# A change to a kernel

A Trainium2 kernel in raw Bass. Each change is traced through the code before it is run; then its result is given, and at the end why.

## The inputs

From the reference program:

~~~python
kernel_name = 'mk_recurrent_d1_jaxref_r8_135a6a'
_drawn_inputs = setup_inputs
def setup_inputs(seed: int=0):
    np.random.seed(seed)
    _w = jnp.asarray
    def _L0_attn_setup():
        import jax, jax.numpy as jnp
        import numpy as np
        NH = 16
        key = jax.random.key(seed)
        ks = jax.random.split(key, 5)
        B, T, D = (2, 256, 256)
        scale = 0.02
        return {'x': jax.random.normal(ks[0], (B, T, D), dtype=jnp.float32), 'Wq': jax.random.normal(ks[1], (D, D), dtype=jnp.float32) * scale, 'Wk': jax.random.normal(ks[2], (D, D), dtype=jnp.float32) * scale, 'Wv': jax.random.normal(ks[3], (D, D), dtype=jnp.float32) * scale, 'Wo': jax.random.normal(ks[4], (D, D), dtype=jnp.float32) * scale}
    _L0_attn_in = _L0_attn_setup()
    def _L0_ffn_setup():
        import jax, jax.numpy as jnp
        import numpy as np
        DIM = 256
        HID = 704
        ZERO_POINT = 128.0
        def _qlinear(x, wq, scale):
            W = (wq.astype(jnp.float32) - ZERO_POINT) * scale[:, None]
            return jnp.einsum('bsd,hd->bsh', x, W)
        key = jax.random.key(seed)
        ks = jax.random.split(key, 7)
        B, S = (4, 256)
        sg = jax.random.uniform(ks[1], (HID,)) * (0.02 / np.sqrt(DIM)) + 0.0001
        su = jax.random.uniform(ks[3], (HID,)) * (0.02 / np.sqrt(DIM)) + 0.0001
        sd = jax.random.uniform(ks[5], (DIM,)) * (0.02 / np.sqrt(HID)) + 0.0001
        return {'x': jax.random.normal(ks[0], (B, S, DIM), dtype=jnp.float32), 'wq_gate': jax.random.randint(ks[2], (HID, DIM), 0, 32, dtype=jnp.int32), 's_gate': sg, 'wq_up': jax.random.randint(ks[4], (HID, DIM), 0, 32, dtype=jnp.int32), 's_up': su, 'wq_down': jax.random.randint(ks[6], (DIM, HID), 0, 32, dtype=jnp.int32), 's_down': sd}
    _L0_ffn_in = _L0_ffn_setup()
    _d = {'L0_attn_x': _L0_attn_in['x'], 'L0_attn_Wq': _L0_attn_in['Wq'], 'L0_attn_Wk': _L0_attn_in['Wk'], 'L0_attn_Wv': _L0_attn_in['Wv'], 'L0_attn_Wo': _L0_attn_in['Wo'], 'L0_ffn_wq_gate': _L0_ffn_in['wq_gate'], 'L0_ffn_s_gate': _L0_ffn_in['s_gate'], 'L0_ffn_wq_up': _L0_ffn_in['wq_up'], 'L0_ffn_s_up': _L0_ffn_in['s_up'], 'L0_ffn_wq_down': _L0_ffn_in['wq_down'], 'L0_ffn_s_down': _L0_ffn_in['s_down']}
    _x0 = _d['L0_attn_x']
    _d['L0_attn_x'] = jax.random.normal(jax.random.fold_in(jax.random.key(seed), 1), (4, 512, 256), dtype=_x0.dtype)
    del _x0
    return _d
def setup_inputs(seed=0):
    import zlib
    import numpy as np
    out = dict(_drawn_inputs(seed))
    spreads = {}
    factors = {'L0_attn_Wq': 8.0,
     'L0_attn_Wk': 8.0,
     'L0_attn_Wv': 8.0,
     'L0_attn_Wo': 8.0,
     'L0_ffn_s_gate': 8.0,
     'L0_ffn_s_up': 8.0,
     'L0_ffn_s_down': 8.0}
    for name, (base, spread) in spreads.items():
        noise = np.random.default_rng([zlib.crc32(name.encode()), seed]).standard_normal(out[name].shape)
        drawn = base * np.exp(spread * noise) if base else spread * noise
        out[name] = jnp.asarray(drawn.astype(out[name].dtype))
    for name, factor in factors.items():
        out[name] = (out[name] * factor).astype(out[name].dtype)
    return out
~~~

## The kernel

This version passes the check below. Parts that the changes do not touch are left out, as marked.

~~~python
from contextlib import ExitStack
import concourse.bass as bass
from concourse import mybir
ALU = mybir.AluOpType
ACT = mybir.ActivationFunctionType
AX = mybir.AxisListType
F32 = mybir.dt.float32
F32R = mybir.dt.float32r
BF16 = mybir.dt.bfloat16
I32 = mybir.dt.int32
P = 128
B, T, D = 4, 512, 256
NH, HD = 16, 16
HID = 704
KD = D // P
TT = T // P
HT = -(-HID // P)
HIDP = HT * P
GH = 4
# ... lines 20 to 23 left out
ROWC = 3 * HD
KS = ROWC + 2
EPS = 1e-5
ZERO_POINT = 128.0
# ... lines 28 to 31 left out
ST, MX, BZ, RING = 0, 2, 4, 5
FILL = {
    0: [("pv", -1, 10)],
    1: [("pv", -1, 11), ("v", 0, 0), ("v", 0, 1)],
    2: [("zt", -1, 3), ("t", 1, 0), ("t", 1, 1), ("c", 0, 1)],
    3: [("pv", 0, 0), ("qk", 1, 0), ("qk", 1, 1)],
# ... lines 38 to 45 stand in the diff
    12: [("zt", 0, 1), ("c", 0, 3), ("gu", 1, 4)],
    13: [("pv", 0, 6), ("gu", 1, 5)],
    14: [("z2", 0, 0), ("gu", 1, 6)],
    15: [("pv", 0, 7), ("gu", 1, 7)],
    16: [("pv", 0, 8), ("gu", 1, 8)],
    17: [("zt", 0, 2), ("c", 1, 0), ("gu", 1, 9)],
# ... lines 52 to 58 stand in the diff
           ("gu", 0, 8), ("m", 0, 5), ("c", 0, 0), ("gu", 0, 9), ("m", 0, 6), ("m", 0, 7)])
HEAD_MIX = HEAD[6:]
def step_units(b, s):
    late = [("gu", 0, GU_HEAD + s)] if b == 0 and s < 2 else []
    return late + [(kind, b + o, n) for kind, o, n in FILL[s] if 0 <= b + o < B]
def last_hidden_step(b):
    return 1 if b else 3
# ... lines 66 to 72 stand in the diff
    if kk < 2:
        return [(2 * kk + e, 0, 0)]
    if kk < 4:
        return [(2 * (kk - 2) + e, 1, 0), (2 * (kk - 2) + e, 3, 3 * P)]
# ... lines 77 to 82 left out
def build(nc, x, wqkvT, woT, wgT, wuT, wdT, sg, su, sd, out):
    with ExitStack() as ctx:
        def sb(name, shape, dt=F32):
            return ctx.enter_context(nc.sbuf_tensor(name, shape, dt))
        def sem(name):
            return ctx.enter_context(nc.semaphore(name))
        ps = ctx.enter_context(nc.psum_tensor("ps", [P, 8, 512], F32))
# ... lines 90 to 93 left out
        xin = sb("xin", [P, TT, D])
        xr = sb("xr", [P, TT, D])
        xn = sb("xn", [P, TT, D])
# ... lines 97 to 100 left out
        woh = sb("woh", [P, KD, D], F32R)
        wol = sb("wol", [P, KD, D], F32R)
        guh = sb("guh", [P, 2, KD, HIDP], F32R)
        gul = sb("gul", [P, 2, KD, HIDP], F32R)
        wdh = sb("wdh", [P, HT, D], F32R)
        wdl = sb("wdl", [P, HT, D], F32R)
        hh = sb("hh", [P, HT, T], F32R)
        hl = sb("hl", [P, HT, T], F32R)
# ... lines 109 to 112 left out
        zh = sb("zh", [P, 2, T], F32R)
        zl = sb("zl", [P, 2, T], F32R)
        u = sb("u", [P, 2, KD, T])
        fth = sb("fth", [P, T])
        ident = sb("ident", [P, P])
# ... lines 118 to 122 left out
        rz = sb("rz", [P, 16])
        stats = sb("stats", [P, TT, 6])
        mv = sb("mv", [P, TT, 2])
        nw = sb("nw", [P, 4, TT])
# ... lines 127 to 137 stand in the diff
        qk_stored = [sem("qk_stored_q"), sem("qk_stored_k")]
        pack_loaded = [sem("pack_loaded_a"), sem("pack_loaded_b")]
        first_pack = sem("first_pack_loaded")
        c_loaded, res_loaded, out_stored = map(sem, ("c_loaded", "res_loaded", "out_stored"))
        consts, pool_step, ones_set, wl_done = map(sem, ("consts", "pool_step", "ones_set", "wl_done"))
        vt_ones, cn_zero, bz_zero = map(sem, ("vt_ones", "cn_zero", "bz_zero"))
        wh_done, guh_done, woh_done, wdh_done = map(sem, ("wh_done", "guh_done", "woh_done", "wdh_done"))
        gul_done, wol_done, wdl_done, sc_step = map(sem, ("gul_done", "wol_done", "wdl_done", "sc_step"))
        stats_done, ln_step, xn_done, xt_ready, xhi_done, xlo_done = map(
            sem, ("stats_done", "ln_step", "xn_done", "xt_ready", "xhi_done", "xlo_done"))
        qk_ready, qhi_done, qlo_done, v_ready, v_done = map(
            sem, ("qk_ready", "qhi_done", "qlo_done", "v_ready", "v_done"))
        gu_ready, tanh_done, gate_done, up_done, h_done, hhi_done, hlo_done = map(
            sem, ("gu_ready", "tanh_done", "gate_done", "up_done", "h_done", "hhi_done", "hlo_done"))
        f_ready, fth_done, u_done = map(sem, ("f_ready", "fth_done", "u_done"))
        sm_ready, max_done, cn_done, ct_ready, ct_copied = map(
            sem, ("sm_ready", "max_done", "cn_done", "ct_ready", "ct_copied"))
        st_ready, exp_done, mask_done, pv_done, z_copied = map(
# ... lines 156 to 162 stand in the diff
        raw_o = flat[:, n_qkv:n_qkv + n_o]
        raw_gu = flat[:, n_qkv + n_o:n_qkv + n_o + n_gu]
        raw_d = zbuf[:].rearrange("p a n -> p (a n)")
        xr2 = xr[:].rearrange("p (a i) d -> p a (i d)", a=2)
        first_stage = [(pt[:, 0, :], pt[:, 1, :]), (xr2[:, 0, :], xr2[:, 1, :]), (u[:, 1, 0, :], u[:, 1, 1, :]),
                       (pt[:, 2, :], hl[:, HT - 1, :].bitcast(F32))]
# ... lines 169 to 174 left out
        def _(sp):
            sp.dma_start(xin[:, 0:2, :], x[0, 0:2 * P].rearrange("(i p) d -> p i d", p=P)).then_inc(x0_loaded[0], 16)
            sp.dma_start(raw_qkv[:, 0:3 * D], wqkvT[0:P]).then_inc(wqkv_loaded, 16)
            g4 = raw_gu.bitcast(I32).rearrange("p (w k n) -> p w k n", w=2, k=KD)
            sp.dma_start(g4[:, 0], wgT.rearrange("(k p) n -> p k n", p=P)).then_inc(gu_loaded[0], 16)
# ... lines 180 to 193 stand in the diff
                sp.wait_ge(xn_done, TT * b)
                sp.dma_start(xin[:], x[b].rearrange("(i p) d -> p i d", p=P)).then_inc(x_loaded, 16)
            def load_residual(b):
                if b:
                    sp.wait_ge(out_stored, 32 * b)
                sp.dma_start(xr[:], x[b].rearrange("(i p) d -> p i d", p=P)).then_inc(res_loaded, 16)
            def store_qk(b, c):
                half, w = c // 2, c % 2
                sp.wait_ge(qlo_done, 4 * b + c + 1)
                if b >= 2:
                    sp.wait_ge(pack_loaded[half], 128 * (b - 1))
                for s in range(2):
                    sp.dma_start(qk_dram[b % 2, w, half, :, s], stage(b, c)[s]).then_inc(qk_stored[w], 16)
            def stack(b, half, w, cols=slice(0, 4), loaded=None):
                loaded = loaded or pack_loaded[half]
                sp.wait_ge(qk_stored[w], 32 * (2 * b + half + 1))
                n = 2 * b + half - 3
                if n >= 0 and w == 0:
                    sp.wait_ge(st_ready, 10 * (n + 1))
                buf, both, again = ((qp, 0, 2 * HD), (kp, HD, 0))[w]
                for r in range(2):
                    src = qk_dram[b % 2, w, half, r::2][cols]
                    sp.dma_start(buf[64 * r + both:64 * r + both + 2 * HD, place(b, half), cols].bitcast(F32),
                                 src.rearrange("a s d n -> (s d) a n")).then_inc(loaded, 16)
                    sp.dma_start(buf[64 * r + again:64 * r + again + HD, place(b, half), cols].bitcast(F32),
                                 src[:, 0].rearrange("a d n -> d a n")).then_inc(loaded, 16)
            def c_rows(b, g):
                sp.wait_ge(ct_copied, NG * b + g + 1)
                for r in range(2):
                    a = 2 * (g % 2)
                    sp.dma_start(qp[64 * r + ROWC:64 * r + KS, place(b, g // 2), a:a + 2, :].bitcast(F32),
                                 ctr[16 * r:16 * r + 16, :].bitcast(F32)).then_inc(c_loaded, 16)
            def store_out(b, n):
                sp.wait_ge(out_done, 2 * b + n + 1)
                sp.dma_start(out[b].rearrange("(i p) d -> p i d", p=P)[:, 2 * n:2 * n + 2, :],
                             xr[:, 2 * n:2 * n + 2, :]).then_inc(out_stored, 16)
            load_x(1)
            store_qk(0, 0)
            store_qk(0, 1)
            stack(0, 0, 0, slice(0, 2), first_pack)
            stack(0, 0, 1, slice(0, 2), first_pack)
            stack(0, 0, 0, slice(2, 4))
            stack(0, 0, 1, slice(2, 4))
# ... lines 237 to 241 left out
            for b in range(B):
                if b + 2 < B:
# ... lines 244 to 247 left out
                if b + 1 < B:
# ... lines 249 to 267 left out
            sp.wait_ge(out_stored, 32 * B)
        @block.tensor
        def _(pe):
            def split3(dst, lh, ll, rh, rl, start, stop):
                nc.tensor.matmul(dst, lh, rh, start=start, stop=False)
                nc.tensor.matmul(dst, lh, rl, start=False, stop=False)
                return nc.tensor.matmul(dst, ll, rh, start=False, stop=stop)
            def take(unit):
                kind, b, n = BEFORE.get(unit, ("", 0, 0))
                if kind == "v":
                    pe.wait_ge(v_done, 2 * b + n + 1)
                elif kind == "t":
                    pe.wait_ge(xlo_done, KD * b + n + 1)
                elif kind == "qk":
                    pe.wait_ge(qlo_done, 4 * b + n + 1)
                elif kind == "gu" and n % 2 == 0:
                    pe.wait_ge(gate_done, HT * b + n // 2 + 1)
                elif kind == "gu":
                    pe.wait_ge(up_done, HT * b + n // 2 + 1)
                elif kind == "dn":
                    pe.wait_ge(u_done, KD * b + n + 1)
                elif kind == "c":
                    pe.wait_ge(ct_copied, NG * b + n + 1)
                elif kind == "zt":
                    pe.wait_ge(zn_done, NG * b + n + 1)
                elif kind == "z2":
# ... lines 294 to 301 stand in the diff
                if k == 0:
                    pe.wait_ge(xn_done, TT * (b + 1))
                for i in range(TT):
                    mm = nc.tensor.transpose(ps[:, bank, i * P:(i + 1) * P], xn[:, i, k * P:(k + 1) * P], ident[:])
                mm.then_inc(xt_ready, 1)
            def project_qk(b, c):
                bank = take(("qk", b, c))
# ... lines 309 to 313 left out
                col = (c % 2) * D + (c // 2) * P
                for k in range(KD):
                    mm = split3(ps[:, bank, :], wh[:, k, col:col + P], wl[:, k, col:col + P],
                                xh[:, k, :], xl[:, k, :], k == 0, k == KD - 1)
                mm.then_inc(qk_ready, 1)
            def project_v(b, n):
                bank = take(("v", b, n))
                if b == 0 and n == 0:
                    pe.wait_ge(wl_done, 2)
                for i in (2 * n, 2 * n + 1):
                    for k in range(KD):
                        rows = slice(i * P, (i + 1) * P)
                        mm = split3(ps[:, bank, (i % 2) * D:(i % 2 + 1) * D], xh[:, k, rows], xl[:, k, rows],
                                    wh[:, k, 2 * D:], wl[:, k, 2 * D:], k == 0, k == KD - 1)
                mm.then_inc(v_ready, 1)
            def gate_up(b, n):
                m, w = n // 2, n % 2
                bank = take(("gu", b, n))
                if b == 0 and m == 0:
                    pe.wait_ge(guh_done, w + 1)
                    pe.wait_ge(gul_done, w + 1)
                cols = slice(m * P, (m + 1) * P)
                for k in range(KD):
# ... lines 337 to 352 stand in the diff
                half, n = g // 2, STEPS * b + m
                if n == 0:
                    pe.wait_ge(first_pack, 128)
                elif kk == 0 and (g % 2 == 0 or n == 5):
# ... lines 357 to 366 left out
                for z in range(len(both[0])):
                    for e in range(2):
                        a, j, c = both[e][z]
                        i = TT - 1 - j
                        w, part, col = (i + 1) * P, slice(64 * e, 64 * e + ROWC), 2 * (g % 2) + a // 2
                        nc.tensor.matmul(ps[:, base + e, c:c + w], qp[part, place(b, half), col, i * P:(i + 1) * P],
                                         kp[part, place(b, half), col, 0:w], start=(z == 0), stop=False)
                for r in range(2):
                    for e in range(2):
                        part = slice(64 * e, 64 * e + 64)
                        bank = ps[:, base + e, :]
# ... lines 378 to 383 left out
                        mm = nc.tensor.matmul(dst, rows2[part, r, :], tri, start=False, stop=(r == 1))
                mm.then_inc(sm_ready, 1)
            def transpose_c(b, g):
                bank = take(("c", b, g))
                pe.wait_ge(cn_done, 2 * (NG * b + g + 1))
                nc.tensor.transpose(ps[:, bank, 0:P], cn[:], ident[:]).then_inc(ct_ready, 1)
            def scores(b, s):
# ... lines 391 to 400 left out
                for z in range(len(both[0])):
                    for e in range(2):
                        a, j, c = both[e][z]
                        part, col = slice(64 * e, 64 * e + KS), 2 * (g % 2) + a // 2
                        mm = nc.tensor.matmul(ps[:, ST + e, c:c + T - j * P],
                                              kp[part, place(b, half), col, j * P:(j + 1) * P],
                                              qp[part, place(b, half), col, j * P:], start=True, stop=True)
                mm.then_inc(st_ready, 1)
            def values(b, n):
                g, part = divmod(n, 3)
# ... lines 411 to 418 left out
                pe.wait_ge(mask_done, STEPS * b + 5 * g + PV_PAIRS[part])
                for j in PV_TILES[part]:
                    for a in range(GH):
                        k, c = SLOT_OF[a, j]
                        mm = nc.tensor.matmul(ps[32 * a:32 * a + HD + 1, BZ, j * P:], vt[:, j, GH * g + a, :],
                                              pt[:, k, c:c + T - j * P], start=(j == 0), stop=(j == 2))
                mm.then_inc(pv_done, 1)
            def transpose_z(b, g):
                bank = take(("zt", b, g))
                pe.wait_ge(z_copied, NG * b + g + 1)
                for i in range(TT):
                    mm = nc.tensor.transpose(ps[:, bank, i * P:(i + 1) * P], zs[:, i * P:(i + 1) * P], ident[:])
                mm.then_inc(zt_ready, 1)
            def transpose_back(b, half):
                bank = take(("z2", b, half))
                pe.wait_ge(zn_done, NG * b + 2 * half + 2)
# ... lines 435 to 460 stand in the diff
                elif kind == "m":
                    maxima(b, n)
                elif kind == "v":
                    project_v(b, n)
                elif kind == "t":
                    transpose_x(b, n)
                elif kind == "qk":
                    project_qk(b, n)
                elif kind == "gu":
                    gate_up(b, n)
                elif kind == "dn":
                    down(b, n)
                elif kind == "c":
                    transpose_c(b, n)
                elif kind == "zt":
                    transpose_z(b, n)
                elif kind == "z2":
# ... lines 478 to 485 stand in the diff
            for c in range(4):
                project_qk(0, c)
            for kind, b, n in HEAD_MIX:
                unit(kind, b, n)
            for b in range(B):
                for s in range(STEPS):
                    scores(b, s)
                    if STEPS * b + s + LEAD < STEPS * B:
                        maxima(*divmod(STEPS * b + s + LEAD, STEPS))
                    for kind, of, n in step_units(b, s):
                        unit(kind, of, n)
            for kind, of, n in tail_units():
                unit(kind, of, n)
        @block.scalar
        def _(act_e):
            act_e.dma_start(xin[:, 2:4, :], x[0, 2 * P:].rearrange("(i p) d -> p i d", p=P)
                            ).then_inc(x0_loaded[1], 16)
            act_e.dma_start(raw_qkv[:, 3 * D:], wqkvT[P:]).then_inc(wqkv_loaded, 16)
            def split_x(b, k):
                act_e.wait_ge(xt_ready, KD * b + k + 1)
                if k == 0 and b:
                    act_e.wait_ge(gu_ready, 2 * HT * b)
                    act_e.wait_ge(v_ready, 2 * b)
                nc.scalar.copy(xh[:, k, :], ps[:, BANK["t", b, k], :]).then_inc(xhi_done, 1)
            def chunk_hi(b, c):
# ... lines 511 to 517 left out
                if b and c == 0:
                    act_e.wait_ge(hlo_done, HT * b)
                if b and c >= 2:
                    act_e.wait_ge(qk_stored[c % 2], 32 * (2 * b + 1))
                nc.scalar.copy(stage(b, c)[0].bitcast(F32R), ps[:, BANK["qk", b, c], :]).then_inc(qhi_done, 1)
# ... lines 523 to 529 left out
            def gate_tanh(b, m):
                act_e.wait_ge(gu_ready, 2 * (HT * b + m) + 1)
                if m < 2 and b:
                    act_e.wait_ge(qk_stored[m % 2], 64 * (b + 1))
                elif m >= 2:
                    act_e.wait_ge(hlo_done, HT * b + m - 1)
                if b == 0 and m == 0:
                    act_e.wait_ge(sc_step, 1)
                nc.scalar.activation(hid[:, m % 2, 0, :], ps[:, BANK["gu", b, 2 * m], :], ACT.Tanh,
                                     scale=hsg[:, m:m + 1]).then_inc(tanh_done, 1)
            def up_copy(b, m):
                act_e.wait_ge(gu_ready, 2 * (HT * b + m) + 2)
                if b == 0 and m == 0:
                    act_e.wait_ge(sc_step, 2)
                nc.scalar.activation(hid[:, m % 2, 1, :], ps[:, BANK["gu", b, 2 * m + 1], :], ACT.Copy,
                                     scale=sgt[:, 2, m:m + 1]).then_inc(up_done, 1)
            def hidden_hi(b, m):
                act_e.wait_ge(h_done, HT * b + m + 1)
                if m == 0 and b:
                    act_e.wait_ge(f_ready, KD * b)
                nc.scalar.copy(hh[:, m, :], hid[:, m % 2, 0, :]).then_inc(hhi_done, 1)
            def ffn_tanh(b, d):
# ... lines 552 to 561 stand in the diff
                if n:
                    act_e.wait_ge(c_loaded, 32 * n)
                nc.scalar.copy(ctr[:], ps[0:32, BANK["c", b, g], 0:P]).then_inc(ct_copied, 1)
            def copy_z(b, g):
# ... lines 566 to 569 left out
                else:
                    act_e.wait_ge(wdh_done, 1)
                    act_e.wait_ge(wdl_done, 1)
                nc.scalar.copy(zs, ps[:, BZ, :]).then_inc(z_copied, 1)
            def z_hi(b, half):
                act_e.wait_ge(z2_ready, 2 * b + half + 1)
                if half == 0 and b:
                    act_e.wait_ge(o_ready, KD * b)
                nc.scalar.copy(zh[:, half, :], ps[:, BANK["z2", b, half], :]).then_inc(zhi_done, 1)
# ... lines 579 to 587 left out
            def unit(kind, b, n):
                if kind == "pv" and n % 3 == 2:
                    copy_z(b, n // 3)
                elif kind == "v":
                    copy_v(b, n)
                elif kind == "t":
                    split_x(b, n)
                elif kind == "qk":
                    chunk_hi(b, n)
                elif kind == "gu" and n % 2 == 0:
                    gate_tanh(b, n // 2)
                    if n:
                        hidden_hi(b, n // 2 - 1)
                elif kind == "gu":
                    up_copy(b, n // 2)
                elif kind == "dn":
                    ffn_tanh(b, n)
                elif kind == "c":
                    copy_c(b, n)
                elif kind == "z2":
                    z_hi(b, n)
            act_e.wait_ge(wqkv_loaded, 32)
            nc.scalar.copy(wh[:].rearrange("p k n -> p (k n)"), raw_qkv).then_inc(wh_done, 1)
            def split_gu_hi(w):
                act_e.wait_ge(gu_loaded[w], 16)
                nc.scalar.activation(guh[:, w].rearrange("p k n -> p (k n)"),
                                     raw_gu[:, w * KD * HIDP:(w + 1) * KD * HIDP].bitcast(I32), ACT.Copy,
                                     bias=-ZERO_POINT).then_inc(guh_done, 1)
# ... lines 616 to 618 left out
            split_gu_hi(1)
            for c in range(4):
                chunk_hi(0, c)
            for kind, b, n in HEAD_MIX:
# ... lines 623 to 633 stand in the diff
            for b in range(B):
                for s in range(STEPS):
                    exps(b, s)
                    if s == last_hidden_step(b):
                        hidden_hi(b, HT - 1)
                    for kind, of, n in step_units(b, s):
                        unit(kind, of, n)
            for kind, of, n in tail_units():
                unit(kind, of, n)
        @block.gpsimd
        def _(pool):
            nc.gpsimd.memset(ident[:], 0.0).then_inc(pool_step, 1)
            nc.gpsimd.memset(rows2[:], 0.0).then_inc(pool_step, 1)
            nc.gpsimd.memset(tri2[:, 0, :], NEG).then_inc(pool_step, 1)
            nc.gpsimd.memset(tri2[:, 1, 0:64], 0.0).then_inc(pool_step, 1)
            nc.gpsimd.memset(tri2[:, 1, 64:P], NEG).then_inc(pool_step, 1)
            nc.gpsimd.memset(u[0:8].rearrange("p a k n -> p (a k n)")[:, 0:3 * T], 1.0).then_inc(ones_set, 1)
            pool.wait_ge(pool_step, 5)
            nc.gpsimd.affine_select(out=ident[:], in_=ident[:], compare_op=ALU.not_equal, fill=1.0, base=0,
                                    pattern=[[-1, P]], channel_multiplier=1).then_inc(consts, 1)
            diag = [(rows2[:, 0, 0:64], tri2[:, 0, 0:64]), (rows2[:, 1, 64:P], tri2[:, 1, 64:P])]
            for one, low in diag:
                nc.gpsimd.affine_select(out=one, in_=one, compare_op=ALU.not_equal, fill=1.0, base=0,
                                        pattern=[[-1, 64]], channel_multiplier=1).then_inc(pool_step, 1)
                nc.gpsimd.affine_select(out=low, in_=low, compare_op=ALU.is_gt, fill=0.0, base=64,
                                        pattern=[[1, 64]], channel_multiplier=-1).then_inc(pool_step, 1)
            pool.wait_ge(pool_step, 9)
            for n, (one, low) in enumerate(diag):
                nc.gpsimd.affine_select(out=one, in_=one, compare_op=ALU.not_equal, fill=1.0, base=-64,
                                        pattern=[[-1, 64]], channel_multiplier=1).then_inc(pool_step, 1)
                nc.gpsimd.affine_select(out=low[0:64], in_=low[0:64], compare_op=ALU.is_gt, fill=0.0, base=0,
# ... lines 665 to 670 stand in the diff
                pool.wait_ge(up_done, HT * b + m + 1)
                nc.gpsimd.tensor_tensor(a, a, hid[:, m % 2, 1, :], ALU.mult).then_inc(h_done, 1)
            def hidden_lo(b, m):
                pool.wait_ge(hhi_done, HT * b + m + 1)
                if b == 0 and m == HT - 1:
# ... lines 676 to 681 stand in the diff
                both = pt[:, 2 * kk:2 * kk + 2, :]
                if kk < 2:
                    parts = [both[:, :, 0:P]]
                elif kk < 4:
# ... lines 686 to 688 left out
                for diag in parts:
                    mm = nc.gpsimd.affine_select(out=diag, in_=diag, compare_op=ALU.is_ge, fill=0.0, base=0,
                                                 pattern=[[0, diag.shape[1]], [1, P]], channel_multiplier=-1)
                mm.then_inc(mask_done, 1)
            def unit(kind, b, n):
                if kind == "gu" and n % 2:
# ... lines 695 to 700 stand in the diff
                for s in range(STEPS):
                    mask(b, s)
                    if s == last_hidden_step(b):
# ... lines 704 to 709 stand in the diff
            nc.vector.memset(cn[:], 0.0).then_inc(cn_zero, 1)
            nc.vector.memset(ps[:, BZ, :], 0.0).then_inc(bz_zero, 1)
            def statistics(b, i):
                if b == 0:
                    dve.wait_ge(x0_loaded[i // 2], 16)
                elif i == 0:
                    dve.wait_ge(x_loaded, 16 * b)
# ... lines 717 to 724 left out
            def variance(b):
# ... lines 726 to 728 left out
                ln(nc.vector.tensor_scalar(v, mv[:, :, 1], EPS, None, ALU.add))
            def first_root():
                ln(nc.vector.tensor_scalar(nwi[:, 0, :], v.bitcast(I32), 1, None, ALU.logical_shift_right))
                ln(nc.vector.tensor_scalar(y.bitcast(I32), nwi[:, 0, :], -1.0, MAGIC, ALU.mult, ALU.add))
# ... lines 733 to 736 left out
            def normalise(b, i):
                if i == 0 and b:
                    dve.wait_ge(xt_ready, KD * b)
                nc.vector.tensor_scalar(xn[:, i, :], xin[:, i, :], mv[:, i, 0:1], nw[:, 1, i:i + 1],
                                        ALU.subtract, ALU.mult).then_inc(xn_done, 1)
            def split_x(b, k):
                dve.wait_ge(xhi_done, KD * b + k + 1)
                nc.vector.tensor_tensor(xl[:, k, :], ps[:, BANK["t", b, k], :], xh[:, k, :].bitcast(F32),
                                        ALU.subtract).then_inc(xlo_done, 1)
            def chunk_lo(b, c):
# ... lines 747 to 750 left out
                nc.vector.tensor_tensor(lo.bitcast(F32R), ps[:, BANK["qk", b, c], :], hi,
                                        ALU.subtract).then_inc(qlo_done, 1)
            def gate(b, m):
                a = hid[:, m % 2, 0, :]
                dve.wait_ge(tanh_done, HT * b + m + 1)
                nc.vector.scalar_tensor_tensor(a, a, 1.0, ps[:, BANK["gu", b, 2 * m], :], ALU.add, ALU.mult
                                               ).then_inc(gate_done, 1)
            def maxima(b, m):
# ... lines 759 to 766 left out
                if kk < 2:
                    mm = nc.vector.tensor_reduce(mg[:, :, kk, 3], both, AX.X, ALU.max, negate=True)
                elif kk < 4:
                    nc.vector.tensor_reduce(mg[:, :, kk - 2, 2], both[:, :, 0:3 * P], AX.X, ALU.max, negate=True)
                    mm = nc.vector.tensor_reduce(mg[:, :, kk - 2, 0], both[:, :, 3 * P:], AX.X, ALU.max, negate=True)
                else:
                    mm = nc.vector.tensor_reduce(mg[:, :, :, 1], both.rearrange("p e (a n) -> p e a n", a=2),
                                                 AX.X, ALU.max, negate=True)
                mm.then_inc(max_done, 1)
                if kk == 4:
                    shift(b, g)
            def shift(b, g):
# ... lines 779 to 788 left out
                nc.vector.tensor_tensor(parts[:, :, 1, :], mg, parts[:, :, 0, :], ALU.subtract).then_inc(cn_done, 1)
            def norm_z(b, g):
                n = NG * b + g
                dve.wait_ge(zt_ready, n + 1)
                src = ps[:, BANK["zt", b, g], :].rearrange("p (i a e) -> p i a e", i=TT, a=GH)
# ... lines 794 to 801 left out
                nc.vector.tensor_tensor(dst, src[:, :, :, 0:HD],
                                        r4.rearrange("p i (a o) -> p i a o", o=1).to_broadcast([P, TT, GH, HD]),
                                        ALU.mult).then_inc(zn_done, 1)
            def z_lo(b, half):
                dve.wait_ge(zhi_done, 2 * b + half + 1)
                nc.vector.tensor_tensor(zl[:, half, :], ps[:, BANK["z2", b, half], :], zh[:, half, :].bitcast(F32),
                                        ALU.subtract).then_inc(zlo_done, 1)
            def gate_f(b, d):
                dve.wait_ge(fth_done, KD * b + d + 1)
# ... lines 811 to 831 stand in the diff
                elif kind == "m":
                    maxima(b, n)
                elif kind == "qk":
                    chunk_lo(b, n)
                elif kind == "gu" and n % 2 == 0:
                    gate(b, n // 2)
                elif kind == "dn":
                    gate_f(b, n)
                elif kind == "zt":
                    norm_z(b, n)
                elif kind == "z2":
# ... lines 843 to 849 stand in the diff
            variance(0)
            first_root()
            for _ in range(NEWTON):
                newton()
# ... lines 854 to 857 left out
            def split_qkv_lo(cols):
                nc.vector.tensor_tensor(wl[:, :, cols], raw3[:, :, cols], wh[:, :, cols].bitcast(F32),
                                        ALU.subtract).then_inc(wl_done, 1)
            split_qkv_lo(slice(0, 2 * D))
            def split_gu_lo(w):
                dve.wait_ge(guh_done, w + 1)
                nc.vector.scalar_tensor_tensor(gul[:, w].rearrange("p k n -> p (k n)"),
                                               raw_gu[:, w * KD * HIDP:(w + 1) * KD * HIDP].bitcast(I32), -ZERO_POINT,
                                               guh[:, w].rearrange("p k n -> p (k n)").bitcast(F32),
                                               ALU.add, ALU.subtract).then_inc(gul_done, 1)
            for k in range(KD):
                split_x(0, k)
            split_qkv_lo(slice(2 * D, 3 * D))
            split_gu_lo(0)
# ... lines 872 to 882 stand in the diff
            statistics(1, 2)
            statistics(1, 3)
            chunk_lo(0, 3)
            for kind, b, n in HEAD_MIX:
                unit(kind, b, n)
                if (kind, n) == ("gu", 0):
                    variance(1)
                    first_root()
                if kind == "gu" and 1 <= n < 1 + NEWTON:
# ... lines 892 to 905 stand in the diff
                for s in range(STEPS):
                    if STEPS * b + s + LEAD < STEPS * B:
                        maxima(*divmod(STEPS * b + s + LEAD, STEPS))
                    for kind, of, n in step_units(b, s):
                        unit(kind, of, n)
                    if b + 2 < B:
# ... lines 912 to 920 left out
            for kind, of, n in tail_units():
                unit(kind, of, n)
# ... lines 923 to 946 left out
~~~

## The check

Each version is built for the chip and then run in the instruction-level simulator with its race detector on. The run must end, and the outputs must be finite and agree with the reference within bounds. A version can fail by a data race, a semaphore race, a deadlock, NaN or inf, wrong values, a read of memory that it has not written, or a refusal by the build. The simulator fills memory that was never written with NaN and refuses most reads of bytes that still belong to an earlier tile. The race detector takes semaphore waits and drains, with what follows from them, as order. Queue order serves between TensorE's matmuls and transposes, except in the row-tile case below; on another engine it does not order a compute instruction's write after an earlier compute instruction's read, whatever the distance. It also counts as data races, when nothing orders them, two engines on one PSUM bank and 32-partition quadrant, reads included; two matmuls from different row tiles of one tiling mode into one bank and quadrant; and two Pool instructions in which different Q7 cores both read or both write the same 16 partitions, the cores being counted from each operand's start partition. A wait on an engine's compute instruction covers its earlier compute instructions. Most reads of SBUF or PSUM bytes last written under another tensor's name are refused, padding included.

## Change 1, to the kernel above

~~~diff
--- before.py
+++ after.py
@@ -38,8 +38,8 @@
     4: [("z2", -1, 1), ("dn", 0, 0)],
     5: [("pv", 0, 1), ("qk", 1, 2), ("o", -1, 0)],
     6: [("pv", 0, 2), ("qk", 1, 3), ("o", -1, 1)],
-    7: [("zt", 0, 0), ("c", 0, 2), ("dn", 0, 1)],
-    8: [("pv", 0, 3), ("y", -1, 0), ("y", -1, 1), ("gu", 1, 0)],
+    7: [("zt", 0, 0), ("c", 0, 2), ("dn", 0, 1), ("r", -1, 0)],
+    8: [("pv", 0, 3), ("r", -1, 1), ("gu", 1, 0)],
     9: [("gu", 1, 1)],
     10: [("pv", 0, 4), ("gu", 1, 2)],
     11: [("pv", 0, 5), ("gu", 1, 3)],
@@ -52,7 +52,7 @@
     18: [("pv", 0, 9), ("gu", 1, 10)],
     19: [("gu", 1, 11)],
 }
-TAIL = [("pv", 0, 10), ("pv", 0, 11), ("zt", 0, 3), ("z2", 0, 1), ("o", 0, 0), ("o", 0, 1), ("y", 0, 0), ("y", 0, 1)]
+TAIL = [("pv", 0, 10), ("pv", 0, 11), ("zt", 0, 3), ("z2", 0, 1), ("o", 0, 0), ("r", 0, 0), ("o", 0, 1), ("r", 0, 1)]
 GU_HEAD = 10
 HEAD = ([("t", 0, 0), ("t", 0, 1)] + [("qk", 0, c) for c in range(4)] + [("gu", 0, n) for n in range(5)]
         + [("m", 0, 0), ("m", 0, 1), ("gu", 0, 5), ("m", 0, 2), ("gu", 0, 6), ("m", 0, 3), ("gu", 0, 7), ("m", 0, 4),
@@ -66,7 +66,7 @@
 def tail_units():
     return [(kind, B - 1 + o, n) for kind, o, n in TAIL]
 IN_RING = [u for u in HEAD + [u for b in range(B) for s in range(STEPS) for u in step_units(b, s)] + tail_units()
-           if u[0] not in ("pv", "m")]
+           if u[0] not in ("pv", "m", "r")]
 BANK = {u: RING + n % 3 for n, u in enumerate(IN_RING)}
 BEFORE = {u: IN_RING[n - 3] for n, u in enumerate(IN_RING) if n >= 3}
 def pair_blocks(kk, e):
@@ -127,11 +127,10 @@
         nwi = sb("nwi", [P, 2, TT], I32)
         sgt = sb("sgt", [P, 3, HT])
         hsg = sb("hsg", [P, HT])
-        sdt = sb("sdt", [P, KD])
-        hsd = sb("hsd", [P, KD])
+        sdb = sb("sdb", [P, D])
         qk_dram = nc.dram_tensor("qk_scratch", [2, 2, 2, 8, 2, HD, T], F32, kind="Internal").ap()
-        x_loaded, wqkv_loaded, wo_loaded, wd_loaded = map(
-            sem, ("x_loaded", "wqkv_loaded", "wo_loaded", "wd_loaded"))
+        x_loaded, wqkv_loaded, wo_loaded, wd_loaded, wd_scaled = map(
+            sem, ("x_loaded", "wqkv_loaded", "wo_loaded", "wd_loaded", "wd_scaled"))
         x0_loaded = [sem("x0_loaded_a"), sem("x0_loaded_b")]
         gu_loaded = [sem("g_loaded"), sem("u_loaded")]
         sc_loaded, kp_ones = map(sem, ("sc_loaded", "kp_ones"))
@@ -156,7 +155,7 @@
             sem, ("st_ready", "exp_done", "mask_done", "pv_done", "z_copied"))
         zt_ready, rz_done, zn_done, z2_ready, zhi_done, zlo_done = map(
             sem, ("zt_ready", "rz_done", "zn_done", "z2_ready", "zhi_done", "zlo_done"))
-        o_ready, fin_done, y_ready, out_done = map(sem, ("o_ready", "fin_done", "y_ready", "out_done"))
+        o_ready, fin_done, out_done = map(sem, ("o_ready", "fin_done", "out_done"))
         flat = pt[:].rearrange("p s n -> p (s n)")
         n_qkv, n_o, n_gu = KD * 3 * D, KD * D, 2 * KD * HIDP
         raw_qkv = flat[:, 0:n_qkv]
@@ -180,14 +179,13 @@
             sp.dma_start(g4[:, 1], wuT.rearrange("(k p) n -> p k n", p=P)).then_inc(gu_loaded[1], 16)
             sp.dma_start(sgt[:, 0, :], sg).then_inc(sc_loaded, 16)
             sp.dma_start(sgt[:, 1, :], su).then_inc(sc_loaded, 16)
-            for k in range(KD):
-                sp.dma_start(sdt[:, k:k + 1], sd[k * P:(k + 1) * P].rearrange("(p o) -> p o", o=1)).then_inc(sc_loaded, 16)
             sp.wait_ge(ones_set, 1)
             for r in range(2):
                 sp.dma_start(kp[64 * r + ROWC:64 * r + KS].rearrange("p s a n -> p (s a n)").bitcast(F32),
                              u[0:8].rearrange("p a k n -> p (a k n)")[:, 0:3 * T]).then_inc(kp_ones, 16)
             sp.dma_start(raw_d.bitcast(I32).rearrange("p (m n) -> p m n", m=HT),
                          wdT.rearrange("(m p) n -> p m n", p=P)).then_inc(wd_loaded, 16)
+            sp.dma_start(sdb[:], sd.partition_broadcast(P)).then_inc(wd_loaded, 16)
             sp.dma_start(raw_o.rearrange("p (k n) -> p k n", k=KD),
                          woT.rearrange("(k p) n -> p k n", p=P)).then_inc(wo_loaded, 16)
             def load_x(b):
@@ -294,8 +292,6 @@
                     pe.wait_ge(zlo_done, 2 * b + n + 1)
                 elif kind == "o":
                     pe.wait_ge(fin_done, KD * b + n + 1)
-                elif kind == "y":
-                    pe.wait_ge(out_done, 2 * b + n + 1)
                 return BANK[unit]
             def transpose_x(b, k):
                 bank = take(("t", b, k))
@@ -337,16 +333,17 @@
                     mm = split3(ps[:, bank, :], guh[:, w, k, cols], gul[:, w, k, cols],
                                 xh[:, k, :], xl[:, k, :], k == 0, k == KD - 1)
                 mm.then_inc(gu_ready, 1)
-            def down(b, d):
-                bank = take(("dn", b, d))
+            def down(b, n):
+                bank = take(("dn", b, n))
                 pe.wait_ge(hlo_done, HT * (b + 1))
                 if b == 0:
                     pe.wait_ge(wdh_done, 1)
                     pe.wait_ge(wdl_done, 1)
-                cols = slice(d * P, (d + 1) * P)
-                for m in range(HT):
-                    mm = split3(ps[:, bank, :], wdh[:, m, cols], wdl[:, m, cols], hh[:, m, :], hl[:, m, :],
-                                m == 0, m == HT - 1)
+                for i in (2 * n, 2 * n + 1):
+                    rows = slice(i * P, (i + 1) * P)
+                    for m in range(HT):
+                        mm = split3(ps[:, bank, (i % 2) * D:(i % 2 + 1) * D], hh[:, m, rows], hl[:, m, rows],
+                                    wdh[:, m, :], wdl[:, m, :], m == 0, m == HT - 1)
                 mm.then_inc(f_ready, 1)
             def maxima(b, m):
                 g, kk = divmod(m, 5)
@@ -435,26 +432,19 @@
                 for i in range(TT):
                     mm = nc.tensor.transpose(ps[:, bank, i * P:(i + 1) * P], zn[:, i, half * P:(half + 1) * P], ident[:])
                 mm.then_inc(z2_ready, 1)
-            def project_out(b, d):
-                bank = take(("o", b, d))
-                if d == 0:
+            def project_out(b, n):
+                bank = take(("o", b, n))
+                if n == 0:
                     pe.wait_ge(zlo_done, 2 * (b + 1))
                     if b == 0:
                         pe.wait_ge(woh_done, 1)
                         pe.wait_ge(wol_done, 1)
-                cols = slice(d * P, (d + 1) * P)
-                for k in range(KD):
-                    mm = split3(ps[:, bank, :], woh[:, k, cols], wol[:, k, cols], zh[:, k, :], zl[:, k, :],
-                                k == 0, k == KD - 1)
+                for i in (2 * n, 2 * n + 1):
+                    rows = slice(i * P, (i + 1) * P)
+                    for k in range(KD):
+                        mm = split3(ps[:, bank, (i % 2) * D:(i % 2 + 1) * D], zh[:, k, rows], zl[:, k, rows],
+                                    woh[:, k, :], wol[:, k, :], k == 0, k == KD - 1)
                 mm.then_inc(o_ready, 1)
-            def transpose_y(b, n):
-                bank = take(("y", b, n))
-                pe.wait_ge(fin_done, KD * (b + 1))
-                for i in (2 * n, 2 * n + 1):
-                    for d in range(KD):
-                        at = (i % 2) * D + d * P
-                        mm = nc.tensor.transpose(ps[:, bank, at:at + P], u[:, b % 2, d, i * P:(i + 1) * P], ident[:])
-                mm.then_inc(y_ready, 1)
             def unit(kind, b, n):
                 if kind == "pv":
                     values(b, n)
@@ -478,8 +468,6 @@
                     transpose_back(b, n)
                 elif kind == "o":
                     project_out(b, n)
-                else:
-                    transpose_y(b, n)
             pe.wait_ge(consts, 1)
             for k in range(KD):
                 transpose_x(0, k)
@@ -552,10 +540,7 @@
                 act_e.wait_ge(f_ready, KD * b + d + 1)
                 if d or b:
                     act_e.wait_ge(u_done, KD * b + d)
-                if b == 0 and d == 0:
-                    act_e.wait_ge(sc_step, 3)
-                nc.scalar.activation(fth[:], ps[:, BANK["dn", b, d], :], ACT.Tanh, scale=hsd[:, d:d + 1]
-                                     ).then_inc(fth_done, 1)
+                nc.scalar.activation(fth[:], ps[:, BANK["dn", b, d], :], ACT.Tanh, scale=0.5).then_inc(fth_done, 1)
             def copy_c(b, g):
                 n = NG * b + g
                 act_e.wait_ge(ct_ready, n + 1)
@@ -623,11 +608,11 @@
                 unit(kind, b, n)
                 if (kind, n) == ("gu", 2):
                     act_e.wait_ge(wo_loaded, 16)
-                    nc.scalar.copy(woh[:].rearrange("p k n -> p (k n)"), raw_o).then_inc(woh_done, 1)
+                    nc.scalar.activation(woh[:].rearrange("p k n -> p (k n)"), raw_o, ACT.Copy, scale=0.5
+                                         ).then_inc(woh_done, 1)
                 if (kind, n) == ("gu", 3):
-                    act_e.wait_ge(wd_loaded, 16)
-                    nc.scalar.activation(wdh[:].rearrange("p m n -> p (m n)"), raw_d.bitcast(I32), ACT.Copy,
-                                         bias=-ZERO_POINT).then_inc(wdh_done, 1)
+                    act_e.wait_ge(wd_scaled, 1)
+                    nc.scalar.copy(wdh[:].rearrange("p m n -> p (m n)"), raw_d).then_inc(wdh_done, 1)
             act_e.wait_ge(wl_done, 2)
             act_e.wait_ge(gul_done, 2)
             act_e.wait_ge(wol_done, 1)
@@ -665,6 +650,12 @@
                                         pattern=[[1, 64]], channel_multiplier=-1).then_inc(pool_step, 1)
             pool.wait_ge(pool_step, 13)
             nc.gpsimd.nop().then_inc(consts, 1)
+            pool.wait_ge(wd_loaded, 32)
+            nc.gpsimd.tensor_scalar(raw_d, raw_d.bitcast(I32), -ZERO_POINT, None, ALU.add).then_inc(pool_step, 1)
+            pool.wait_ge(pool_step, 14)
+            raw_d3 = raw_d.rearrange("p (m n) -> p m n", m=HT)
+            nc.gpsimd.tensor_tensor(raw_d3, raw_d3, sdb[:].rearrange("p (o n) -> p o n", o=1).to_broadcast([P, HT, D]),
+                                    ALU.mult).then_inc(wd_scaled, 1)
             def hidden(b, m):
                 a = hid[:, m % 2, 0, :]
                 pool.wait_ge(gate_done, HT * b + m + 1)
@@ -676,6 +667,14 @@
                     pool.wait_ge(qk_stored[1], 64)
                 nc.gpsimd.tensor_tensor(hl[:, m, :], hid[:, m % 2, 0, :], hh[:, m, :].bitcast(F32),
                                         ALU.subtract).then_inc(hlo_done, 1)
+            def residual(b, n):
+                if (b, n) == (B - 1, 1):
+                    return
+                pool.wait_ge(fin_done, KD * b + n + 1)
+                if n == 0:
+                    pool.wait_ge(res_loaded, 16 * (b + 1))
+                part = xr[:, 2 * n:2 * n + 2, :].rearrange("p i d -> p (i d)")
+                nc.gpsimd.tensor_tensor(part, u[:, b % 2, n, :], part, ALU.add).then_inc(out_done, 1)
             def mask(b, s):
                 kk = s % 5
                 pool.wait_ge(exp_done, STEPS * b + s + 1)
@@ -695,6 +694,8 @@
                     hidden(b, n // 2)
                 elif kind == "gu" and n:
                     hidden_lo(b, n // 2 - 1)
+                elif kind == "r":
+                    residual(b, n)
             for kind, b, n in HEAD_MIX:
                 unit(kind, b, n)
             for b in range(B):
@@ -704,6 +705,8 @@
                         hidden_lo(b, HT - 1)
                     for kind, of, n in step_units(b, s):
                         unit(kind, of, n)
+            for kind, of, n in tail_units():
+                unit(kind, of, n)
         @block.vector
         def _(dve):
             nc.vector.memset(vt[:, :, :, HD:HD + 1], 1.0).then_inc(vt_ones, 1)
@@ -811,21 +814,20 @@
                 if d == 0 and b == 0:
                     dve.wait_ge(kp_ones, 32)
                 if d == 0 and b >= 2:
-                    dve.wait_ge(y_ready, 2 * (b - 1))
+                    dve.wait_ge(out_done, 2 * (b - 1))
                 nc.vector.scalar_tensor_tensor(u[:, b % 2, d, :], fth[:], 1.0, ps[:, BANK["dn", b, d], :],
                                                ALU.add, ALU.mult).then_inc(u_done, 1)
-            def finish(b, d):
-                dve.wait_ge(o_ready, KD * b + d + 1)
-                ud = u[:, b % 2, d, :]
-                nc.vector.scalar_tensor_tensor(ud, ps[:, BANK["o", b, d], :], hsd[:, d:d + 1], ud,
-                                               ALU.mult, ALU.mult).then_inc(fin_done, 1)
+            def finish(b, n):
+                dve.wait_ge(o_ready, KD * b + n + 1)
+                un = u[:, b % 2, n, :]
+                nc.vector.tensor_tensor(un, ps[:, BANK["o", b, n], :], un, ALU.mult).then_inc(fin_done, 1)
             def residual(b, n):
-                dve.wait_ge(y_ready, 2 * b + n + 1)
-                if n == 0:
-                    dve.wait_ge(res_loaded, 16 * (b + 1))
-                part = xr[:, 2 * n:2 * n + 2, :]
-                nc.vector.tensor_tensor(part, ps[:, BANK["y", b, n], :].rearrange("p (i d) -> p i d", i=2), part,
-                                        ALU.add).then_inc(out_done, 1)
+                if (b, n) != (B - 1, 1):
+                    return
+                dve.wait_ge(fin_done, KD * b + n + 1)
+                dve.wait_ge(res_loaded, 16 * (b + 1))
+                part = xr[:, 2 * n:2 * n + 2, :].rearrange("p i d -> p (i d)")
+                nc.vector.tensor_tensor(part, u[:, b % 2, n, :], part, ALU.add).then_inc(out_done, 1)
             def unit(kind, b, n):
                 if kind == "t":
                     split_x(b, n)
@@ -843,7 +845,7 @@
                     z_lo(b, n)
                 elif kind == "o":
                     finish(b, n)
-                elif kind == "y":
+                elif kind == "r":
                     residual(b, n)
             for i in range(TT):
                 statistics(0, i)
@@ -872,11 +874,10 @@
             chunk_lo(0, 0)
             split_gu_lo(1)
             chunk_lo(0, 1)
-            dve.wait_ge(sc_loaded, 64)
+            dve.wait_ge(sc_loaded, 32)
             nc.vector.tensor_scalar(hsg[:], sgt[:, 0, :], 0.5, None, ALU.mult).then_inc(sc_step, 1)
             dve.wait_ge(sc_step, 1)
             nc.vector.tensor_tensor(sgt[:, 2, :], hsg[:], sgt[:, 1, :], ALU.mult).then_inc(sc_step, 1)
-            nc.vector.tensor_scalar(hsd[:], sdt[:], 0.5, None, ALU.mult).then_inc(sc_step, 1)
             statistics(1, 0)
             statistics(1, 1)
             chunk_lo(0, 2)
@@ -892,14 +893,14 @@
                     newton()
                 if (kind, n) == ("gu", 3):
                     dve.wait_ge(woh_done, 1)
-                    nc.vector.tensor_tensor(wol[:].rearrange("p k n -> p (k n)"), raw_o,
-                                            woh[:].rearrange("p k n -> p (k n)").bitcast(F32),
-                                            ALU.subtract).then_inc(wol_done, 1)
+                    nc.vector.scalar_tensor_tensor(wol[:].rearrange("p k n -> p (k n)"), raw_o, 0.5,
+                                                   woh[:].rearrange("p k n -> p (k n)").bitcast(F32),
+                                                   ALU.mult, ALU.subtract).then_inc(wol_done, 1)
                 if (kind, n) == ("gu", 4):
                     dve.wait_ge(wdh_done, 1)
-                    nc.vector.scalar_tensor_tensor(wdl[:].rearrange("p m n -> p (m n)"), raw_d.bitcast(I32),
-                                                   -ZERO_POINT, wdh[:].rearrange("p m n -> p (m n)").bitcast(F32),
-                                                   ALU.add, ALU.subtract).then_inc(wdl_done, 1)
+                    nc.vector.tensor_tensor(wdl[:].rearrange("p m n -> p (m n)"), raw_d,
+                                            wdh[:].rearrange("p m n -> p (m n)").bitcast(F32),
+                                            ALU.subtract).then_inc(wdl_done, 1)
             for i in range(TT):
                 normalise(1, i)
             for b in range(B):
~~~

### Trace

1. The hunks, in order.
 - `FILL`, `TAIL`: `("y", …)` becomes `("r", …)`, at steps 7 and 8 and in the tail.
 - `IN_RING`: "r" is excluded, so `BANK` and `BEFORE` are renumbered over banks 5, 6, 7.
 - `sdt`, `hsd` go; `sdb` [128, 256] arrives; `wd_scaled` is added and `y_ready` removed.
 - SP: the `sd` slice loads go; `sd.partition_broadcast(P)` counts on `wd_loaded`.
 - PE: `down` and `project_out` emit tokens on partitions; `transpose_y` and its `take` branch go.
 - ACT: tanh scale is 0.5; `woh` is halved; `wdh` is copied after `wd_scaled`.
 - Pool: converts and scales `raw_d`; gains `residual`, "r" and a tail loop.
 - DVE: `gate_f` waits on `out_done`; `finish` multiplies without a scale; `residual` runs only for (3, 1); `sc_loaded` 64 becomes 32; `wol` and `wdl` change form.

2. Ring. Does any unit lose its release wait? Kinds left in the ring are t, qk, gu, v, c, zt, z2, dn, o, each with a branch in `take`. In a middle batch, steps 7 to 10 give zt(b,0), c(b,2), dn(b,1), gu(b+1,0), gu(b+1,1), gu(b+1,2). gu(b+1,0) therefore waits on zt(b,0)'s `zn_done`, the next on `ct_copied`, the third on `u_done`. Those consumers stand earlier in their queues, so nothing circular appears. In the tail, zt(3,3), z2(3,1), o(3,0), o(3,1): o(3,1) waits on `zn_done` of zt(3,3). No "r" reaches `take`, as PE's `unit` has no branch for it.

3. Weight preparation. `raw_d` spans `zbuf`, 6*256 = 1536 words. SP's two DMAs bring `wd_loaded` to 32, and Pool waits for exactly 32, the full total. Pool's `pool_step` stands at 5 + 4 + 4 = 13; the in-place `tensor_scalar` makes 14, and `pool.wait_ge(pool_step, 14)` stands before the multiply. Both start at partition 0, so each Q7 core keeps its own partitions. Operands are SBUF only, legal for Pool. ACT reads `raw_d` after `wd_scaled`, DVE after `wdh_done`. `zs` is written only after `wdh_done` and `wdl_done`. SP has no wait but `ones_set` ahead of these loads, and Pool raises that early, so Pool's wait is satisfiable.

4. Arithmetic. Formerly the result was o * 0.5*sd * (tanh(0.5*sd*f)+1) * f. Now the scale is inside f: `wdh + wdl` holds (wq-128)*sd, u = (tanh(0.5*f)+1)*f, and o carries 0.5 through `woh` and `wol = 0.5*raw_o - woh`. The product is the same.
 With `lhsT` = `hh[:, m, rows]` [128,128] and `rhs` = `wdh[:, m, :]` [128,256], the output is tokens by D in half a bank. For n = 1, i = 2 fills columns 0:256 and i = 3 fills 256:512; `part` is `xr[:, 2:4]` flattened as (i d), which matches.

5. Two groups per bank: does the second `start=True` spoil the first? The Trainium skill (PSUM page) says `first_mm` clears bits, not data, over the bank. Group i even has ended before i odd starts, and nothing accumulates onto it later. Closed by the order of the `for i` loop.

6. Scales. `hsg` and `sgt[:, 2]` make `sc_step` 1 and 2; printed waits ask 1 and 2, and the wait for 3 left with `hsd`. `sc_loaded` receives two DMAs, 32, and DVE waits for 32.

7. `u` reuse. Can `gate_f(2,0)` overwrite u[:,0] while Pool still reads it? It waits `out_done` ≥ 2*(2-1) = 2, both residuals of batch 0. Those lie in batch 1 at steps 7 and 8, ahead of batch 2 step 4, so there is no deadlock. For b = 3 the wait is 4. DVE's `finish` rereads its own u; `o_ready` follows PE `take`s that waited `u_done` long before.

8. Pool residual. r(b,0) waits `fin_done` 2b+1 and `res_loaded` 16(b+1); r(b,1) waits 2b+2. Each adds u to its own half of `xr` and increments `out_done`. The SP lines that call `load_residual` are left out, so its placement cannot be followed. `load_residual(b)` itself waits `out_stored` ≥ 32*b, all stores of earlier batches.

9. Who increments `out_done`? Pool does for (0,0) to (3,0), seven times; Pool returns early at `(b, n) == (B - 1, 1)`. DVE does once, for (3,1). The readers are `gate_f` (2 and 4) and `store_out`, with `sp.wait_ge(out_done, 2 * b + n + 1)`.
 For b ≤ 2: can DVE's increment arrive early? It follows `res_loaded` ≥ 64, hence `load_residual(3)`, hence `out_stored` ≥ 96, hence all six earlier stores. Closed for those waits and for `gate_f`.

10. For b = 3, n = 0, SP waits for 7. Before it the count is 6. Two increments remain: Pool's (3,0) and DVE's (3,1). Is DVE's ordered after Pool's? DVE's tail runs `finish(3,0)`, skips r(3,0), runs `finish(3,1)` after `o_ready` 8, waits `fin_done` 8 and `res_loaded` 64, then adds and increments. On PE, `project_out(3,1)` waits through `take` for `zn_done` only, and `zlo_done` is asked at n = 0. None of these depends on Pool's add. Pool starts after `fin_done` 7 and needs nothing from DVE's add.
 So 7 can be reached as 6 + Pool or as 6 + DVE. In the second case SP stores `xr[:, 0:2, :]` while Pool may still be writing it. Before the change one engine, DVE, made both increments in sequence, so 7 could mean only (3,0).

11. Could timing rescue it? Pool has a head start of one output projection and one multiply, so the values would probably come out right. The check does not count timing as order, and no wait or drain orders the two here. The call of `store_out(3, 0)` itself is left out, but half 0 of the last batch must be stored and the helper's count for it is 7. Were half 1 stored first, SP would already hold 8 and the ambiguity would close; the natural order is 0 then 1.

12. Ranking. The weight path, ring, layout and reuse of `u` close. The one fault is the `out_done` wait at 7, which increments from two unordered engines can meet, at the end of the run. The unordered store of `xr` is its consequence, so a semaphore race is the forecast ahead of a data race.

Verdict before the run: it fails with a semaphore race (chance of passing: 13 in 100).

### Result

The version failed with a semaphore race.

~~~text
SemaphoreRace: DVE (I-4539) increments semaphore 173:out_done from 7 to 8 and is not ordered after SP (I-289)'s wait for it >= 7, which can be met by Pool (I-3834) (incremented it to 7) and also by this update: on hardware the wait may pass after either.
~~~

## Trying a fix

Step 10 found this: SP's `out_done` wait for 7 is `store_out(3, 0)`, Pool's increment to 7 is (3,0), and DVE's 7 to 8 is (3,1). DVE needs a wait for Pool's seventh increment; placed in its `residual`, it leaves both adds on their engines.

~~~diff
--- before.py
+++ after.py
@@ -826,4 +826,5 @@
                     return
                 dve.wait_ge(fin_done, KD * b + n + 1)
+                dve.wait_ge(out_done, 2 * b + n)
                 dve.wait_ge(res_loaded, 16 * (b + 1))
                 part = xr[:, 2 * n:2 * n + 2, :].rearrange("p i d -> p (i d)")
~~~

For (3,1) the new wait asks 7, which only Pool's seven increments can supply. DVE's increment then follows those that SP's wait for 7 counted, so neither SP wait is ambiguous. Pool's (3,0) needs `fin_done` 7 and `res_loaded` 64, and DVE has finished (3,0) by then, so no cycle appears. What remains is a second fault in left-out lines, such as the placement of the residual loads, or a numerical one that the race hid. Chance of passing: 89 in 100.

The patched version passed the check.

The pass confirms that DVE's wait for 7 closes the ambiguity without a deadlock; the patched version was not run on a chip. The patch cures the fault but adds more order than needed: DVE's add on `xr[:, 2:4]` now always follows Pool's add on the other half. A separate semaphore for (3, 1), awaited in `store_out(3, 1)`, would not force that order.

## Why change 1 failed

The rule behind the result's message: for a wait for at least a count, an increment that the wait did not count, and that could stand in for one that it counted, must be ordered after that wait, or after the increments that it counted. Before the change DVE's queue gave the second kind of order, since one engine made every `out_done` increment in turn.

A chip could be harmed: the architecture page of the Trainium skill says that engines run in parallel and synchronise only through semaphores. If DVE came first, SP could store `xr[:, 0:2, :]` before Pool's add landed.

The trace in hindsight. The forecast was right, and steps 9 and 10 decided it. The message settles step 11's doubt about the left-out call: the wait for 7 is issued, and DVE's increment is not ordered after it. The placement of the `load_residual` calls in step 8 rests on left-out lines, but the patched version, with those lines unchanged, shows no deadlock there. Step 11's remark that values would probably come out right is a guess about timing, which no run tested.

To carry over. When part of a unit's work moves to another engine, list every increment of its completion semaphore by engine, and for each wait ask whether an increment from the other engine could stand in for one that the wait means to count. It is safe if it is ordered after the wait, or after the increments that the wait counted.
